# A change to a kernel

A Trainium2 kernel in raw Bass for eight cores. Each change is traced through the code before it is run; then its result is given, and at the end why.

## The inputs

From the reference program:

~~~python
kernel_name = 'mk_seq_postln_d1_jaxref_2048_18c506'
~~~

The reference program's inputs, by name, type and shape, before any split over the cores:

~~~text
L0_attn_x: float32 [2, 4096, 2048]
L0_attn_wq: float32 [2048, 2048]
L0_attn_wk: float32 [2048, 2048]
L0_attn_wv: float32 [2048, 2048]
L0_attn_wo: float32 [2048, 2048]
L0_attn_fq1_w: float32 [128, 128]
L0_attn_fq1_b: float32 [128]
L0_attn_fq2_w: float32 [128, 128]
L0_attn_fq2_b: float32 [128]
L0_attn_fk1_w: float32 [128, 128]
L0_attn_fk1_b: float32 [128]
L0_attn_fk2_w: float32 [128, 128]
L0_attn_fk2_b: float32 [128]
L0_attn_norm_w: float32 [128]
L0_ffn_W_g: float32 [8192, 2048]
L0_ffn_W_u: float32 [8192, 2048]
L0_ffn_W_d: float32 [2048, 8192]
~~~

## The kernel

This version passes the check below. Parts that the changes do not touch are left out, as marked.

~~~python
import contextlib
import numpy as np
import concourse.bass as bass
import concourse.mybir as mybir
from concourse.bass_utils import run_bass_kernel_spmd
F32 = mybir.dt.float32
BF16 = mybir.dt.bfloat16
AF = mybir.ActivationFunctionType
ALU = mybir.AluOpType
AX = mybir.AxisListType
H, DK, D, T, R, NCORE = 16, 128, 2048, 1024, 8192, 8
SCALE = float(DK) ** -0.5
G = 4
NCH = 8
OWN = 6
NT = G * NCH
MAGIC = 1.5 * 2.0 ** 23
NR = R // 128
RING = 5
PRING = 10
def jk(n, h):
    g, c = divmod(n, NCH)
    return 40 * g + (4 * c if c <= OWN else 32) + h
def jq(n, h):
    return jk(n, h) + 4
def nsu(g, i):
    return 13 * g + i
def build_nc():
    nc = bass.Bass("TRN2", target_bir_lowering=False)
    def din(name, shape):
        return nc.dram_tensor(name, shape, F32, kind="ExternalInput").ap()
# ... lines 32 to 42 left out
    out = nc.dram_tensor("out", [8, 128, D], F32, kind="ExternalOutput").ap()
    root = contextlib.ExitStack()
    with root:
        base = -(-nc.sbuf_base // 64) * 64
        def at(name, kib, ncols, dtype):
            return nc.alloc_sbuf_tensor_at(name, [128, ncols], dtype, offset=base + int(kib * 1024))
        PS = [root.enter_context(nc.psum_tensor(f"ps{i}", [128, 512], F32)) for i in range(8)]
        def sem(name):
            return root.enter_context(nc.semaphore(name))
        fT = [at(f"fT{i}", 0.25 * i, 128, BF16) for i in range(4)]
        mask4 = at("mask4", 1, 512, BF16)
        bc = at("bc", 2, 5, F32)
        eps5 = at("eps5", 2.0625, 1, F32)
        eps8 = at("eps8", 2.125, 1, F32)
        mag = at("mag", 2.1875, 1, F32)
        ssq = [at(f"ssq{i}", 2.25 + 0.0625 * i, 4, F32) for i in range(2)]
        srt = [at(f"srt{i}", 2.375 + 0.0625 * i, 4, F32) for i in range(2)]
        rst = [at(f"rst{i}", 2.5 + 0.0625 * i, 4, F32) for i in range(2)]
        st = [at(f"st{i}", 2.75 + 0.25 * i, 24, F32) for i in range(2)]
        mv = [at(f"mv{i}", 3.25 + 0.0625 * i, 2, F32) for i in range(2)]
        sd = [at(f"sd{i}", 3.375 + 0.0625 * i, 1, F32) for i in range(2)]
        rs = [at(f"rs{i}", 3.5 + 0.0625 * i, 1, F32) for i in range(2)]
# ... lines 65 to 71 left out
        nm = [at(f"nm{i}", 4.5 + 0.0625 * i, 1, F32) for i in range(2)]
        ox = at("ox", 6, 8 * 2048, BF16)
        oxv = ox[:, :].rearrange("p (t j c) -> p t j c", j=16, c=128)
# ... lines 75 to 88 left out
        iot = at("iot", 194, 512, F32)
# ... lines 90 to 94 left out
        wob = [at(f"wob{j}", wo_at[j // 4] + 4 * (j % 4), 2048, BF16) for j in range(H)]
        acc_at = [70, 78, 102, 110, 158, 134, 142, 150]
        acc = [at(f"acc{t}", acc_at[t], D, F32) for t in range(8)]
        tq = at("tq", 194, D, F32)
        qb = [at("qb0", 202, D, BF16), at("qb1", 166, D, BF16)]
# ... lines 100 to 109 left out
        c_dv = sem("c_dv")
        d_f = [sem(f"d_f{i}") for i in range(4)]
# ... lines 112 to 134 left out
        v_or = sem("v_or")
        d_ot = [sem(f"d_ot{s}") for s in range(2)]
        v_nw = sem("v_nw")
        d_wo = [sem(f"d_wo{j}") for j in range(H)]
        d_xr = [sem(f"d_xr{t}") for t in range(8)]
        p_wo = sem("p_wo")
        v_u = sem("v_u")
        v_st = sem("v_st")
        v_mv = sem("v_mv")
        a_sd = sem("a_sd")
        v_sm = sem("v_sm")
        v_y = sem("v_y")
        a_s2 = sem("a_s2")
        a_t = sem("a_t")
        v_cl = sem("v_cl")
        v_q = sem("v_q")
        d_xq = [sem(f"d_xq{t}") for t in range(8)]
        d_g = [sem(f"d_g{s}") for s in range(RING)]
        d_u = [sem(f"d_u{s}") for s in range(RING)]
# ... lines 154 to 163 left out
        v_n = sem("v_n")
        a_n = sem("a_n")
        d_out = sem("d_out")
        def ups(lo, hi):
            for rt in range(lo, hi):
                if rt < 3:
                    if rt == 0:
                        for half in range(2):
                            for r in range(3):
                                yield 3 * half + r, r, half
                    continue
                for half in range(2):
                    yield 2 * rt + half, rt, half
        def up_done(rt):
            return 3 + rt + 1 if rt < 3 else 2 * rt + 2
        block = root.enter_context(nc.Block())
        @block.tensor
        def _(e):
            def xq_(n, q):
                return xs[n % 3][q][:, :].rearrange("p (d t) -> p d t", t=512)
            def headchain(n, h, w, dsem, bank):
                g = n // NCH
                e.wait_ge(dsem[h], 16 * (g + 1))
                wv_ = w[h][:, :].rearrange("p (d e) -> p d e", e=128)
                for q in range(4):
                    e.wait_ge(d_x[n % 3][q], 16 * (n // 3 + 1))
                    for i in range(4):
                        dt = 4 * q + i
                        m = e.matmul(PS[bank][:, :], wv_[:, dt, :], xq_(n, q)[:, i, :],
                                     start=(dt == 0), stop=(dt == 15))
                m.then_inc(p_kq, 1)
            def K(n, h):
                if h >= 2:
                    e.wait_ge(v_kb, jk(n, h - 2) + 1)
                elif n > 0:
                    if n % NCH == 7 or n % NCH == 0:
                        e.wait_ge(v_kb, jq(n - 1, 2 + h) + 1)
                    else:
                        e.wait_ge(a_v, 4 * (n - 1) + 3 + h)
                headchain(n, h, wkb, d_wk, h % 2)
            def Q(n, h):
                if h >= 2:
                    e.wait_ge(v_kb, jq(n, h - 2) + 1)
                else:
                    e.wait_ge(a_v, 4 * n + 3 + h)
                headchain(n, h, wqb, d_wq, h % 2)
            def V(n, tt):
                g = n // NCH
                if tt >= 2:
                    e.wait_ge(a_v, 4 * n + tt - 1)
                else:
                    e.wait_ge(v_kb, jk(n, 2 + tt) + 1)
                for q in range(4):
                    e.wait_ge(d_wv[q], 16 * (g + 1))
                    wv_ = wvb[q][:, :].rearrange("p (d e) -> p d e", e=512)
                    for i in range(4):
                        dt = 4 * q + i
                        m = e.matmul(PS[tt % 2][:, :], xq_(n, q)[:, i, tt * 128:(tt + 1) * 128],
                                     wv_[:, i, :], start=(dt == 0), stop=(dt == 15))
                m.then_inc(p_v, 1)
            def F(j, which):
                e.wait_ge(v_kb, j + 1)
                if j > 0:
                    e.wait_ge(a_t1, j)
                e.matmul(PS[2][:, :], fT[which][:, :], kb[j % 3][:, :],
                         start=True, stop=True).then_inc(p_f1, 1)
                if j > 0:
                    e.wait_ge(v_pr, j)
                e.matmul(PS[3][:, :], fT[which + 1][:, :], kb[j % 3][:, :],
                         start=True, stop=True).then_inc(p_f2, 1)
            def SU(n, tiles, first):
                g = n // NCH
                s = n % 3
                for t in tiles:
                    for h in range(4):
                        m = e.matmul(PS[4 + g % 2][:, h * 128:(h + 1) * 128], ktv[s][:, h, t, :],
                                     vtv[s][:, t, h * 128:(h + 1) * 128],
                                     start=(first and t == 0 and h == 0), stop=(h == 3),
                                     skip_group_check=True)
                m.then_inc(p_su, 1)
            def SUchunk(n):
                g = n // NCH
                e.wait_ge(d_kt[n % 3], 16 * (n // 3 + 1))
                e.wait_ge(a_v, 4 * n + 4)
                if n % NCH == 0 and g >= 2:
                    e.wait_ge(a_sb, 8 * (g - 2) + 8)
                SU(n, range(4), n % NCH == 0)
            def SC(g, i):
                n = g * NCH + OWN + i // 4
                t, k = i % 4, 8 * g + i
                e.wait_ge(v_pr, jq(n, 3) + 1)
                if k > 0:
                    e.wait_ge(v_ms, k)
                for h in range(4):
                    m = e.matmul(PS[6][:, h * 128:(h + 1) * 128], kfv[n % 3][:, h, t, :],
                                 q2v[n % 2][:, h, t, :], start=(h == 0), stop=(h == 3))
                m.then_inc(p_sc, 1)
            def OU(g, i):
                n = g * NCH + OWN + i // 4
                t, k = i % 4, 8 * g + i
                e.wait_ge(v_ms, k + 1)
                e.wait_ge(a_sb, k + 1)
                e.wait_ge(a_v, 4 * n + 4)
                if k > 0:
                    e.wait_ge(v_or, k)
                for h in range(4):
                    o_ = PS[7][:, h * 128:(h + 1) * 128]
                    e.matmul(o_, ms[k % 2][:, h * 128:(h + 1) * 128],
                             vtv[n % 3][:, t, h * 128:(h + 1) * 128],
                             start=(h == 0), stop=False)
                    m = e.matmul(o_, q2v[n % 2][:, h, t, :], sbf[k % 2][:, h * 128:(h + 1) * 128],
                                 start=False, stop=(h == 3))
                m.then_inc(p_o, 1)
                if i < 7:
                    e.wait_ge(d_kt[n % 3], 16 * (n // 3 + 1))
                    SU(n, [t], False)
            for i in range(4):
                e.wait_ge(d_f[i], 16)
            for n in range(NT):
                g, c = divmod(n, NCH)
                K(n, 0)
                if n > 0 and (c == 7 or c == 0):
                    F(jq(n - 1, 3), 0)
                if c == 1 and g > 0:
# ... lines 288 to 295 left out
                F(jk(n, 1), 2)
                if c == 0 and g > 0:
                    OU(g - 1, 4)
                    SC(g - 1, 5)
                K(n, 3)
                F(jk(n, 2), 2)
                if 0 < c <= OWN:
                    SUchunk(n - 1)
                if c == 7:
                    OU(g, 0)
                    SC(g, 1)
                V(n, 0)
                F(jk(n, 3), 2)
                if c == 0 and g > 0:
# ... lines 310 to 314 left out
                    SC(g, 2)
                V(n, 2)
                if c == 0 and g > 0:
                    OU(g - 1, 6)
                    SC(g - 1, 7)
                V(n, 3)
                if c == 7:
                    OU(g, 2)
                    SC(g, 3)
                if c >= OWN:
                    Q(n, 0)
                    Q(n, 1)
                    F(jq(n, 0), 0)
                    if c == 7:
                        OU(g, 3)
                    Q(n, 2)
                    F(jq(n, 1), 0)
                    Q(n, 3)
                    F(jq(n, 2), 0)
            def wo_part(tt, os_, lo, hi):
                for jt in range(lo, hi):
                    e.wait_ge(d_wo[jt], 16)
                    m = e.matmul(PS[os_][:, :], oxv[:, tt, jt, :],
                                 wob[jt][:, os_ * 512:(os_ + 1) * 512],
                                 start=(jt == 0), stop=(jt == 15))
                if hi == 16:
                    m.then_inc(p_wo, 1)
            def wo_first(tt, os_):
                if tt > 0:
                    e.wait_ge(v_u, 4 * (tt - 1) + os_ + 1)
                e.wait_ge(v_nw, 16 + tt + 1)
                wo_part(tt, os_, 0, 12)
            def wo_last(tt):
                e.wait_ge(v_nw, 24 + tt + 1)
                for os_ in range(4):
                    wo_part(tt, os_, 12, 16)
            last = jq(NT - 1, 3)
            e.wait_ge(v_kb, last)
            wo_first(0, 0)
            F(last, 0)
# ... lines 355 to 367 left out
            for tt in range(1, 8):
                for os_ in range(4):
                    wo_first(tt, os_)
                    if tt == 1 and os_ == 1:
                        OU(3, 7)
                wo_last(tt)
            def up(k, rt, half):
                s = rt % RING
                if k < 6:
                    for t in range(4 * half, 4 * half + 4):
                        e.wait_ge(d_xq[t], 16)
                if k < 4:
                    e.wait_ge(v_u, 32)
                for ps, ring, sg_, dn, pd in ((k % 2, gb, a_gs, a_g, p_g), (2 + k % 2, ub, a_us, v_p, p_u)):
                    w_ = ring[s][:, :].rearrange("p (d r) -> p d r", r=128)
                    e.wait_ge(sg_, rt + 1)
                    if k >= 2:
                        e.wait_ge(dn, k - 1)
                    for dt in range(16):
                        m = e.matmul(PS[ps][:, :], w_[:, dt, :], oxv[:, 4 * half:4 * half + 4, dt, :],
                                     start=(dt == 0), stop=(dt == 15))
                    m.then_inc(pd, 1)
            def down(rg, os_, tt, i):
                if i >= 4:
                    e.wait_ge(v_a, i - 3)
                for r in range(8):
                    m = e.matmul(PS[4 + i % 4][:, :], pb[(8 * rg + r) % PRING][:, tt * 128:(tt + 1) * 128],
                                 dbv[os_][:, r, :], start=(r == 0), stop=(r == 7))
                m.then_inc(p_d, 1)
            def down_group(rg):
                e.wait_ge(v_p, up_done(8 * rg + 7))
                if rg == 0:
                    e.wait_ge(v_or, 32)
                for a in range(32):
                    os_, tt = (a // 8, a % 8) if rg < 7 else (a % 4, a // 4)
                    e.wait_ge(a_ds, 4 * rg + os_ + 1)
                    down(rg, os_, tt, 32 * rg + a)
# ... lines 405 to 412 left out
        def _(e):
            def evac(j, bank):
                e.wait_ge(p_kq, j + 1)
                if j >= 3:
                    e.wait_ge(p_f2, j - 2)
                e.tensor_copy(kb[j % 3][:, :], PS[bank][:, :]).then_inc(v_kb, 1)
            def product(j, b2, dst):
                e.wait_ge(p_f2, j + 1)
                e.wait_ge(a_t1, j + 1)
                e.scalar_tensor_tensor(dst, PS[3][:, :], bc[:, b2:b2 + 1], t1[j % 2][:, :],
                                       op0=ALU.add, op1=ALU.mult).then_inc(v_pr, 1)
            def kproduct(n, h):
                if h == 0 and n >= 3:
                    e.wait_ge(d_kt[n % 3], 16 * (n // 3))
                    if n % NCH in (1, 2):
                        e.wait_ge(p_sc, 8 * (n // NCH) - (4 if n % NCH == 1 else 0))
                product(jk(n, h), 3, kfm[n % 3][:, h * 512:(h + 1) * 512])
            def qproduct(n, h):
                g = n // NCH
                if h == 0 and g > 0:
                    e.wait_ge(p_o, 8 * (g - 1) + (4 if n % NCH == OWN else 8))
                product(jq(n, h), 1, q2[n % 2][:, h * 512:(h + 1) * 512])
            def mask(g, i):
                k = 8 * g + i
                e.wait_ge(p_sc, k + 1)
                if k >= 2:
                    e.wait_ge(p_o, k - 1)
                e.tensor_tensor(ms[k % 2][:, :], PS[6][:, :], mask4[:, :], op=ALU.mult).then_inc(v_ms, 1)
            def sums(g, i):
                k = 8 * g + i
                e.wait_ge(a_sq, k + 1)
                e.reduce_sum(ssq[k % 2][:, :], sq[:, :].rearrange("p (h e) -> p h e", e=128),
                             axis=AX.X).then_inc(v_sq, 1)
            def scale(g, i):
                k = 8 * g + i
                e.wait_ge(a_sr, k + 1)
                e.reciprocal(rst[k % 2][:, :], srt[k % 2][:, :]).then_inc(v_rs, 1)
                e.wait_ge(v_rs, k + 1)
                if k >= 2:
                    e.wait_ge(d_ot[k % 2], 16 * (k // 2))
                e.tensor_tensor(orm[k % 2][:, :].rearrange("p (h e) -> p h e", e=128),
                                PS[7][:, :].rearrange("p (h e) -> p h e", e=128),
                                rst[k % 2][:, :].unsqueeze(2).to_broadcast([128, 4, 128]),
                                op=ALU.mult).then_inc(v_or, 1)
            def normw(g, i):
                k = 8 * g + i
                o_ = oxv[:, i, 4 * g:4 * g + 4, :]
                e.wait_ge(d_ot[k % 2], 16 * (k // 2 + 1))
                e.tensor_scalar(o_, o_, bc[:, 4:5], None, op0=ALU.mult).then_inc(v_nw, 1)
            e.wait_ge(c_po, 1)
            e.tensor_scalar(mask4[:, :], iot[:, :], 0.0, None, op0=ALU.is_ge).then_inc(c_dv, 1)
            e.wait_ge(d_c, 16)
            e.tensor_scalar(bc[:, 0:1], bc[:, 0:1], SCALE, None, op0=ALU.mult).then_inc(c_dv, 1)
            e.wait_ge(c_dv, 2)
            for n in range(NT):
                g, c = divmod(n, NCH)
                evac(jk(n, 0), 0)
                if n > 0 and (c == 7 or c == 0):
                    qproduct(n - 1, 3)
                if c == 1 and g > 0:
                    normw(g - 1, 6)
                    sums(g - 1, 7)
                evac(jk(n, 1), 1)
                if c == 1 and g > 0:
                    scale(g - 1, 7)
                kproduct(n, 0)
                if c == 7:
                    mask(g, 0)
                if c == 0 and g > 0:
                    mask(g - 1, 4)
                    normw(g - 1, 3)
                evac(jk(n, 2), 0)
                kproduct(n, 1)
                if c == 1 and g > 0:
                    normw(g - 1, 7)
                if c == 0 and g > 0:
                    sums(g - 1, 4)
                    mask(g - 1, 5)
                evac(jk(n, 3), 1)
                if c == 0 and g > 0:
                    scale(g - 1, 4)
                kproduct(n, 2)
                if c == 7:
                    sums(g, 0)
                    mask(g, 1)
                kproduct(n, 3)
                if c == 7:
                    scale(g, 0)
                if c == 0 and g > 0:
                    normw(g - 1, 4)
                    sums(g - 1, 5)
                    mask(g - 1, 6)
                    scale(g - 1, 5)
                if c == 7:
                    sums(g, 1)
                    mask(g, 2)
                    scale(g, 1)
                    normw(g, 0)
                if c == 0 and g > 0:
                    normw(g - 1, 5)
                    sums(g - 1, 6)
                    mask(g - 1, 7)
                    scale(g - 1, 6)
                if c == 7:
                    sums(g, 2)
                    mask(g, 3)
                    scale(g, 2)
                    normw(g, 1)
                if c >= OWN:
                    evac(jq(n, 0), 0)
                    evac(jq(n, 1), 1)
                    qproduct(n, 0)
                    if c == 7:
                        sums(g, 3)
                    evac(jq(n, 2), 0)
                    if c == 7:
                        scale(g, 3)
                        normw(g, 2)
                    qproduct(n, 1)
                    evac(jq(n, 3), 1)
                    qproduct(n, 2)
            def resid(tt, os_):
                i = 4 * tt + os_
                r = tt % 2
                u_ = acc[tt][:, os_ * 512:(os_ + 1) * 512]
                e.wait_ge(p_wo, i + 1)
                if os_ == 0:
                    e.wait_ge(d_xr[tt], 16)
                e.tensor_tensor(u_, PS[os_][:, :], u_, op=ALU.add).then_inc(v_u, 1)
                e.wait_ge(v_u, i + 1)
                if tt >= 2 and os_ == 0:
                    e.wait_ge(v_mv, tt - 1)
                e.bn_stats(st[r][:, os_ * 6:(os_ + 1) * 6], u_).then_inc(v_st, 1)
            SM = 5
            def stats(tt):
                r = tt % 2
                e.wait_ge(v_st, 4 * tt + 4)
                if tt >= 2:
                    e.wait_ge(a_sd, tt - 1)
                e.bn_aggr(mv[r][:, :], st[r][:, :]).then_inc(v_mv, 1)
            def quant1(tt):
                r = tt % 2
                b = SM * tt
                e.wait_ge(a_sd, tt + 1)
                e.reciprocal(rs[r][:, :], sd[r][:, :]).then_inc(v_sm, 1)
                e.wait_ge(v_sm, b + 1)
                e.tensor_scalar(acc[tt][:, :], acc[tt][:, :], mv[r][:, 0:1], rs[r][:, :],
                                op0=ALU.subtract, op1=ALU.mult).then_inc(v_y, 1)
                if tt >= 2:
                    e.wait_ge(a_s2, tt - 1)
                e.tensor_scalar(vy[r][:, :], mv[r][:, 1:2], rs[r][:, :], rs[r][:, :],
                                op0=ALU.mult, op1=ALU.mult).then_inc(v_sm, 1)
                e.wait_ge(v_y, tt + 1)
                e.reduce_max(am[r][:, :], acc[tt][:, :], axis=AX.X,
                             apply_absolute_value=True).then_inc(v_sm, 1)
                e.wait_ge(v_sm, b + 3)
                e.reciprocal(ra[r][:, :], am[r][:, :]).then_inc(v_sm, 1)
                e.wait_ge(v_sm, b + 4)
                if tt >= 2:
                    e.wait_ge(a_t, tt - 1)
                e.tensor_scalar(qs[r][:, :], ra[r][:, :], 127.0, None, op0=ALU.mult).then_inc(v_sm, 1)
            def quant2(tt):
                r = tt % 2
                e.wait_ge(a_s2, tt + 1)
                e.reciprocal(rs2[r][:, :], sd2[r][:, :]).then_inc(v_cl, 1)
                e.wait_ge(v_cl, 3 * tt + 1)
                e.tensor_scalar(ds_[r][:, :], am[r][:, :], rs2[r][:, :], 1.0 / 127.0,
                                op0=ALU.mult, op1=ALU.mult).then_inc(v_cl, 1)
                e.wait_ge(a_t, tt + 1)
                e.tensor_scalar(tq[:, :], tq[:, :], MAGIC - 128.0, MAGIC + 127.0,
                                op0=ALU.max, op1=ALU.min).then_inc(v_cl, 1)
                e.wait_ge(v_cl, 3 * tt + 3)
                if tt >= 2:
                    e.wait_ge(d_xq[tt - 2], 16)
                e.tensor_scalar(qb[r][:, :], tq[:, :], MAGIC, ds_[r][:, :],
                                op0=ALU.subtract, op1=ALU.mult).then_inc(v_q, 1)
            qproduct(NT - 1, 3)
            mask(3, 4)
            normw(3, 3)
            sums(3, 4)
            mask(3, 5)
            scale(3, 4)
            sums(3, 5)
            mask(3, 6)
            scale(3, 5)
            normw(3, 4)
            for os_ in range(4):
                resid(0, os_)
            sums(3, 6)
            mask(3, 7)
            scale(3, 6)
            normw(3, 5)
            stats(0)
            sums(3, 7)
            scale(3, 7)
            normw(3, 6)
            quant1(0)
            normw(3, 7)
            for tt in range(1, 8):
                for os_ in range(2):
                    resid(tt, os_)
                quant2(tt - 1)
                for os_ in range(2, 4):
                    resid(tt, os_)
                stats(tt)
                quant1(tt)
            quant2(7)
            def mul(k, rt, half):
                s = rt % PRING
                e.wait_ge(p_u, k + 1)
                e.wait_ge(a_g, k + 1)
                if rt >= PRING and half == 0:
                    e.wait_ge(p_d, 32 * ((rt - PRING) // 8 + 1))
                e.tensor_tensor(pb[s][:, half * 512:(half + 1) * 512], PS[2 + k % 2][:, :],
                                sg[k % 2][:, :], op=ALU.mult).then_inc(v_p, 1)
            def add(rg, os_, tt, i):
                o_ = acc[tt][:, os_ * 512:(os_ + 1) * 512]
                e.wait_ge(p_d, i + 1)
                e.tensor_tensor(o_, PS[4 + i % 4][:, :], o_, op=ALU.add).then_inc(v_a, 1)
            e.wait_ge(p_wo, 32)
            for rg in range(8):
                for k, rt, half in ups(8 * rg + (1 if rg > 0 else 0), 8 * rg + 8):
                    mul(k, rt, half)
                if rg < 7:
                    for k, rt, half in ups(8 * rg + 8, 8 * rg + 9):
                        mul(k, rt, half)
                if rg == 0:
                    e.wait_ge(a_t, 8)
                else:
                    e.wait_ge(v_a, 32 * rg)
                for a in range(32):
                    os_, tt = (a // 8, a % 8) if rg < 7 else (a % 4, a // 4)
                    add(rg, os_, tt, 32 * rg + a)
                    if rg == 7:
                        e.wait_ge(v_a, 32 * rg + a + 1)
                        if tt >= 2 and os_ == 0:
                            e.wait_ge(v_n, 7 * (tt - 2) + 5)
                        e.bn_stats(st[tt % 2][:, os_ * 6:(os_ + 1) * 6],
                                   acc[tt][:, os_ * 512:(os_ + 1) * 512]).then_inc(v_n, 1)
                        if os_ == 3:
                            r = tt % 2
                            b = 7 * tt
                            e.wait_ge(v_n, b + 4)
                            if tt >= 2:
                                e.wait_ge(a_n, 2 * (tt - 2) + 1)
                            e.bn_aggr(mv[r][:, :], st[r][:, :]).then_inc(v_n, 1)
                            e.wait_ge(a_n, 2 * tt + 1)
                            e.reciprocal(rs[r][:, :], sd[r][:, :]).then_inc(v_n, 1)
                            e.wait_ge(v_n, b + 6)
                            e.scalar_tensor_tensor(nm[r][:, :], mv[r][:, 0:1], -1.0, rs[r][:, :],
                                                   op0=ALU.mult, op1=ALU.mult).then_inc(v_n, 1)
        @block.scalar
        def _(e):
            def bias1(j, b1, scale):
                e.wait_ge(p_f1, j + 1)
                if j >= 2:
                    e.wait_ge(v_pr, j - 1)
                e.activation(t1[j % 2][:, :], PS[2][:, :], AF.Identity, bias=bc[:, b1:b1 + 1],
                             scale=scale).then_inc(a_t1, 1)
            def kbias(n, h):
                bias1(jk(n, h), 2, 1.0)
            def qbias(n, h):
                bias1(jq(n, h), 0, SCALE)
            def vevac(n, tt):
                e.wait_ge(p_v, 4 * n + tt + 1)
                if tt == 0 and n >= 3:
# ... lines 679 to 684 left out
                    else:
                        e.wait_ge(p_o, 8 * g + 8)
                e.copy(vtm[n % 3][:, tt * 512:(tt + 1) * 512], PS[tt % 2][:, :]).then_inc(a_v, 1)
            def cast(g, i):
                k = 8 * g + i
                e.wait_ge(p_su, nsu(g, 6 + i))
                if k >= 2:
                    e.wait_ge(p_o, k - 1)
                e.copy(sbf[k % 2][:, :], PS[4 + g % 2][:, :]).then_inc(a_sb, 1)
            def square(g, i):
                k = 8 * g + i
                e.wait_ge(p_o, k + 1)
                if k > 0:
                    e.wait_ge(v_sq, k)
                e.activation(sq[:, :], PS[7][:, :], AF.Square).then_inc(a_sq, 1)
            def roots(g, i):
                k = 8 * g + i
                e.wait_ge(v_sq, k + 1)
                if k >= 2:
                    e.wait_ge(v_rs, k - 1)
                e.activation(srt[k % 2][:, :], ssq[k % 2][:, :], AF.Sqrt, bias=eps5[:, :],
                             scale=1.0 / DK).then_inc(a_sr, 1)
            def o_tail(g, i):
                square(g, i)
                roots(g, i)
                if i < 7:
                    cast(g, i + 1)
            e.wait_ge(c_po, 4)
            e.wait_ge(c_dv, 2)
            for n in range(NT):
                g, c = divmod(n, NCH)
                if n > 0 and (c == 7 or c == 0):
                    qbias(n - 1, 3)
                if c == 1 and g > 0:
                    o_tail(g - 1, 7)
# ... lines 720 to 749 left out
            o_tail(3, 5)
            o_tail(3, 6)
            def dev(tt):
                r = tt % 2
                e.wait_ge(v_mv, tt + 1)
                e.activation(sd[r][:, :], mv[r][:, 1:2], AF.Sqrt, bias=eps5[:, :]).then_inc(a_sd, 1)
            def dev2(tt):
                r = tt % 2
                e.wait_ge(v_sm, 5 * tt + 2)
                if tt >= 2:
                    e.wait_ge(v_cl, 3 * (tt - 2) + 1)
                e.activation(sd2[r][:, :], vy[r][:, :], AF.Sqrt, bias=eps8[:, :]).then_inc(a_s2, 1)
                e.wait_ge(v_sm, 5 * tt + 5)
                if tt > 0:
                    e.wait_ge(v_q, tt)
                e.activation(tq[:, :], acc[tt][:, :], AF.Identity, bias=mag[:, :],
                             scale=qs[r][:, :]).then_inc(a_t, 1)
            def signs(rt):
                s = rt % RING
                e.wait_ge(d_g[s], 16 * (rt // RING + 1))
                e.sign(gb[s][:, :], gb[s][:, :]).then_inc(a_gs, 1)
                e.wait_ge(d_u[s], 16 * (rt // RING + 1))
                e.sign(ub[s][:, :], ub[s][:, :]).then_inc(a_us, 1)
            def dsigns(k):
                e.wait_ge(d_d[k % 4], 16 * (k // 4 + 1))
                e.sign(db[k % 4][:, :], db[k % 4][:, :]).then_inc(a_ds, 1)
            dev(0)
            o_tail(3, 7)
            dev2(0)
            for tt in range(1, 8):
                dev(tt)
                dev2(tt)
                if tt in (4, 5):
                    signs(tt - 4)
            def silu(k):
                e.wait_ge(p_g, k + 1)
                if k >= 2:
                    e.wait_ge(v_p, k - 1)
                e.activation(sg[k % 2][:, :], PS[k % 2][:, :], AF.Silu).then_inc(a_g, 1)
            signs(2)
            for k in range(2 * NR):
                silu(k)
                if k % 2 == 1:
                    rt = (k - 1) // 2 + 3
                    if rt < NR:
                        signs(rt)
                    if (k // 2) % 2 == 0:
                        dsigns(k // 4)
            for tt in range(8):
                r = tt % 2
                e.wait_ge(v_n, 7 * tt + 5)
                e.activation(sd[r][:, :], mv[r][:, 1:2], AF.Sqrt, bias=eps5[:, :]).then_inc(a_n, 1)
                e.wait_ge(v_n, 7 * tt + 7)
                e.activation(acc[tt][:, :], acc[tt][:, :], AF.Identity, bias=nm[r][:, :],
                             scale=rs[r][:, :]).then_inc(a_n, 1)
        @block.gpsimd
        def _(e):
            def load(dst, src, sem_):
                e.dma_start(out=dst, in_=src).then_inc(sem_, 16)
            def xload(n):
                if n >= 3:
                    m = n - 3
                    if m % NCH >= OWN:
                        e.wait_ge(p_kq, jq(m, 3) + 1)
                    else:
                        e.wait_ge(p_v, 4 * m + 4)
                for q in range(4):
                    load(xs[n % 3][q][:, :], xT[n % NCH, q], d_x[n % 3][q])
            def kload(g, h):
                if g > 0:
                    e.wait_ge(p_kq, jk(8 * g - 1, h) + 1)
                load(wkb[h][:, :], wk[4 * g + h], d_wk[h])
            def qload(g):
                for h in range(4):
                    if g > 0:
                        e.wait_ge(p_kq, jq(8 * g - 1, h) + 1)
                    load(wqb[h][:, :], wq[4 * g + h], d_wq[h])
            def vload(g):
                if g > 0:
                    e.wait_ge(p_v, 4 * (8 * g - 1) + 4)
                for q in range(4):
                    load(wvb[q][:, :], wv[g, q], d_wv[q])
# ... lines 832 to 855 left out
            def woload(j):
                load(wob[j][:, :], wo[j], d_wo[j])
# ... lines 858 to 878 left out
            for s in range(2):
                e.wait_ge(d_ot[s], 256)
            e.wait_ge(v_or, 32)
            def guload(rt):
                s = rt % RING
                if rt >= RING:
                    o = rt - RING
                    k = 3 + o if o < 3 else 2 * o + 1
                    e.wait_ge(p_u, k + 1)
                load(gb[s][:, :], wg[rt], d_g[s])
                load(ub[s][:, :], wu[rt], d_u[s])
            def dload(k):
                rg, os_ = divmod(k, 4)
                if rg > 0:
                    e.wait_ge(p_d, 32 * (rg - 1) + 8 * (os_ + 1))
                load(db[os_][:, :], wd[rg, os_], d_d[os_])
# ... lines 895 to 900 left out
            dload(1)
            e.wait_ge(v_q, 8)
            dload(2)
            dload(3)
            for rt in range(5, NR):
                guload(rt)
                rg, r = divmod(rt, 8)
                if rg > 0 and r >= 4:
                    dload(4 * rg + r - 4)
            for tt in range(8):
                e.wait_ge(a_n, 2 * tt + 2)
                e.dma_start(out=out[tt], in_=acc[tt][:, :]).then_inc(d_out, 16)
            e.wait_ge(d_out, 128)
        @block.sync
        def _(e):
            def ktr(n):
                e.wait_ge(v_pr, jk(n, 3) + 1)
                if n >= 3:
                    g, c = divmod(n - 3, NCH)
                    if c < OWN:
                        e.wait_ge(p_su, nsu(g, c) + 1)
                    else:
                        e.wait_ge(p_su, nsu(g, 10 if c == OWN else 13))
                e.dma_start_transpose(out=ktm[n % 3][:, :].rearrange("p (b d) -> p b d", d=128),
                                      in_=kfm[n % 3][:, :]).then_inc(d_kt[n % 3], 16)
            def otr(g, i):
                k = 8 * g + i
                e.wait_ge(v_or, k + 1)
                e.dma_start_transpose(out=oxv[:, i, 4 * g:4 * g + 4, :],
                                      in_=orm[k % 2][:, :]).then_inc(d_ot[k % 2], 16)
            for n in range(NT):
                g, c = divmod(n, NCH)
                if c == 1 and g > 0:
                    otr(g - 1, 7)
                if c == 0 and g > 0:
                    otr(g - 1, 4)
                ktr(n)
                if c == 0 and g > 0:
                    otr(g - 1, 5)
                    otr(g - 1, 6)
                if c == 7:
                    for i in range(4):
                        otr(g, i)
            for i in range(4, 8):
                otr(3, i)
            for tt in range(8):
                e.wait_ge(v_q, tt + 1)
                e.wait_ge(p_wo, 4 * tt + 4)
                e.dma_start_transpose(out=oxv[:, tt, :, :], in_=qb[tt % 2][:, :]).then_inc(d_xq[tt], 16)
    return nc
_NC_CACHE = None
def kernel(L0_attn_x, L0_attn_wq, L0_attn_wk, L0_attn_wv, L0_attn_wo,
           L0_attn_fq1_w, L0_attn_fq1_b, L0_attn_fq2_w, L0_attn_fq2_b,
           L0_attn_fk1_w, L0_attn_fk1_b, L0_attn_fk2_w, L0_attn_fk2_b,
           L0_attn_norm_w, L0_ffn_W_g, L0_ffn_W_u, L0_ffn_W_d):
    def a32(a):
        return np.asarray(a, dtype=np.float32)
    def lay(a):
        return np.ascontiguousarray(a)
    def heads(w):
        w = a32(w)
        n = w.shape[0] // 128
        return lay(w.reshape(n, 128, 16, 128).transpose(0, 3, 2, 1)).reshape(n, 128, 2048)
    def quarters(w):
        w = a32(w)
        n = w.shape[0] // 512
        return lay(w.reshape(n, 512, 4, 4, 128).transpose(0, 2, 4, 3, 1)).reshape(n, 4, 128, 2048)
    x = a32(L0_attn_x)
    wd = a32(L0_ffn_W_d)
    ws = {
        "wk": heads(L0_attn_wk), "wq": heads(L0_attn_wq), "wv": quarters(L0_attn_wv),
        "wo": lay(a32(L0_attn_wo).T).reshape(H, 128, D),
        "wg": heads(L0_ffn_W_g), "wu": heads(L0_ffn_W_u),
        "wd": lay(wd.reshape(4, 512, 8, 8, 128).transpose(2, 0, 4, 3, 1)).reshape(8, 4, 128, 4096),
        "fw": lay(np.stack([a32(a).T for a in (L0_attn_fq1_w, L0_attn_fq2_w,
                                               L0_attn_fk1_w, L0_attn_fk2_w)])),
        "cols": lay(np.stack([a32(a) for a in (L0_attn_fq1_b, L0_attn_fq2_b, L0_attn_fk1_b,
                                               L0_attn_fk2_b, L0_attn_norm_w)], axis=1)),
    }
    in_maps = []
    for c in range(NCORE):
        b, q = c // 4, c % 4
        n = T * (q + 1)
        xkv = np.zeros((4 * T, D), dtype=np.float32)
        xkv[4 * T - n:] = x[b, :n]
        m = {"xT": quarters(xkv), "xr": lay(x[b, q * T:(q + 1) * T]).reshape(8, 128, D)}
        m.update(ws)
        in_maps.append(m)
    global _NC_CACHE
    if _NC_CACHE is None:
        _NC_CACHE = build_nc()
    res = run_bass_kernel_spmd(_NC_CACHE, in_maps, core_ids=list(range(NCORE)))
    outa = np.empty((2, 4096, D), dtype=np.float32)
    for c in range(NCORE):
        b, q = c // 4, c % 4
        outa[b, q * T:(q + 1) * T] = res.results[c]["out"].reshape(T, D)
    return outa
~~~

## The check

Each version is built for the chip and then run in the instruction-level simulator with its race detector on. The run must end, and the outputs must be finite and agree with the reference within bounds. A version can fail by a data race, a semaphore race, a deadlock, NaN or inf, wrong values, a read of memory that it has not written, or a refusal by the build. The simulator fills memory that was never written with NaN and refuses most reads of bytes that still belong to an earlier tile. The race detector takes semaphore waits and drains, with what follows from them, as order. Queue order serves between TensorE's matmuls and transposes, except in the row-tile case below; on another engine it does not order a compute instruction's write after an earlier compute instruction's read, whatever the distance. It also counts as data races, when nothing orders them, two engines on one PSUM bank and 32-partition quadrant, reads included; two matmuls from different row tiles of one tiling mode into one bank and quadrant; and two Pool instructions in which different Q7 cores both read or both write the same 16 partitions, the cores being counted from each operand's start partition. A wait on an engine's compute instruction covers its earlier compute instructions. Most reads of SBUF or PSUM bytes last written under another tensor's name are refused, padding included.

## Change 1, to the kernel above

~~~diff
--- before.py
+++ after.py
@@ -16,6 +16,7 @@
 NT = G * NCH
 MAGIC = 1.5 * 2.0 ** 23
 NR = R // 128
+XPE = 4
 RING = 5
 PRING = 10
 def jk(n, h):
@@ -52,6 +53,7 @@
         fT = [at(f"fT{i}", 0.25 * i, 128, BF16) for i in range(4)]
         mask4 = at("mask4", 1, 512, BF16)
         bc = at("bc", 2, 5, F32)
+        ident = at("ident", 4.75, 128, BF16)
         eps5 = at("eps5", 2.0625, 1, F32)
         eps8 = at("eps8", 2.125, 1, F32)
         mag = at("mag", 2.1875, 1, F32)
@@ -144,6 +146,9 @@
         a_sd = sem("a_sd")
         v_sm = sem("v_sm")
         v_y = sem("v_y")
+        a_y = sem("a_y")
+        p_xt = sem("p_xt")
+        e_xt = [sem(f"e_xt{i}") for i in range(2)]
         a_s2 = sem("a_s2")
         a_t = sem("a_t")
         v_cl = sem("v_cl")
@@ -222,6 +227,9 @@
                                      wv_[:, i, :], start=(dt == 0), stop=(dt == 15))
                 m.then_inc(p_v, 1)
             def F(j, which):
+                if j == jk(0, 0) or j == jq(OWN, 0):
+                    e.wait_ge(d_f[which], 16)
+                    e.wait_ge(d_f[which + 1], 16)
                 e.wait_ge(v_kb, j + 1)
                 if j > 0:
                     e.wait_ge(a_t1, j)
@@ -277,8 +285,6 @@
                 if i < 7:
                     e.wait_ge(d_kt[n % 3], 16 * (n // 3 + 1))
                     SU(n, [t], False)
-            for i in range(4):
-                e.wait_ge(d_f[i], 16)
             for n in range(NT):
                 g, c = divmod(n, NCH)
                 K(n, 0)
@@ -299,8 +305,6 @@
                     SC(g - 1, 5)
                 K(n, 3)
                 F(jk(n, 2), 2)
-                if 0 < c <= OWN:
-                    SUchunk(n - 1)
                 if c == 7:
                     OU(g, 0)
                     SC(g, 1)
@@ -318,6 +322,8 @@
                     OU(g - 1, 6)
                     SC(g - 1, 7)
                 V(n, 3)
+                if 0 < c <= OWN:
+                    SUchunk(n - 1)
                 if c == 7:
                     OU(g, 2)
                     SC(g, 3)
@@ -333,7 +339,8 @@
                     F(jq(n, 2), 0)
             def wo_part(tt, os_, lo, hi):
                 for jt in range(lo, hi):
-                    e.wait_ge(d_wo[jt], 16)
+                    if tt == 0 and os_ == 0:
+                        e.wait_ge(v_nw, jt + 1)
                     m = e.matmul(PS[os_][:, :], oxv[:, tt, jt, :],
                                  wob[jt][:, os_ * 512:(os_ + 1) * 512],
                                  start=(jt == 0), stop=(jt == 15))
@@ -342,10 +349,24 @@
             def wo_first(tt, os_):
                 if tt > 0:
                     e.wait_ge(v_u, 4 * (tt - 1) + os_ + 1)
-                e.wait_ge(v_nw, 16 + tt + 1)
+                if os_ == 0:
+                    e.wait_ge(d_ot[tt % 2], 16 * ((16 + tt) // 2 + 1))
                 wo_part(tt, os_, 0, 12)
+            def xtr(tt):
+                e.wait_ge(c_dv, 3)
+                e.wait_ge(v_q, tt + 1)
+                if tt == XPE:
+                    e.wait_ge(v_or, 32)
+                for b in range(4):
+                    if tt > XPE:
+                        e.wait_ge(e_xt[b // 2], 2 * (tt - 1 - XPE) + b % 2 + 1)
+                    for j in range(4 * b, 4 * b + 4):
+                        m = e.matmul(PS[4 + b][:, (j % 4) * 128:(j % 4 + 1) * 128],
+                                     qb[tt % 2][:, j * 128:(j + 1) * 128], ident[:, :],
+                                     start=(j % 4 == 0), stop=(j % 4 == 3))
+                    m.then_inc(p_xt, 1)
             def wo_last(tt):
-                e.wait_ge(v_nw, 24 + tt + 1)
+                e.wait_ge(d_ot[tt % 2], 16 * ((24 + tt) // 2 + 1))
                 for os_ in range(4):
                     wo_part(tt, os_, 12, 16)
             last = jq(NT - 1, 3)
@@ -371,16 +392,22 @@
                     if tt == 1 and os_ == 1:
                         OU(3, 7)
                 wo_last(tt)
+                if tt > XPE:
+                    xtr(tt - 1)
             def up(k, rt, half):
                 s = rt % RING
-                if k < 6:
-                    for t in range(4 * half, 4 * half + 4):
+                if k == 0:
+                    for t in range(4):
                         e.wait_ge(d_xq[t], 16)
-                if k < 4:
-                    e.wait_ge(v_u, 32)
+                if k == 3:
+                    xtr(7)
+                    for i in range(2):
+                        e.wait_ge(e_xt[i], 2 * (8 - XPE))
                 for ps, ring, sg_, dn, pd in ((k % 2, gb, a_gs, a_g, p_g), (2 + k % 2, ub, a_us, v_p, p_u)):
                     w_ = ring[s][:, :].rearrange("p (d r) -> p d r", r=128)
                     e.wait_ge(sg_, rt + 1)
+                    if k < 2:
+                        e.wait_ge(v_u, 28 + ps + 1)
                     if k >= 2:
                         e.wait_ge(dn, k - 1)
                     for dt in range(16):
@@ -454,23 +481,21 @@
                                 PS[7][:, :].rearrange("p (h e) -> p h e", e=128),
                                 rst[k % 2][:, :].unsqueeze(2).to_broadcast([128, 4, 128]),
                                 op=ALU.mult).then_inc(v_or, 1)
-            def normw(g, i):
-                k = 8 * g + i
-                o_ = oxv[:, i, 4 * g:4 * g + 4, :]
-                e.wait_ge(d_ot[k % 2], 16 * (k // 2 + 1))
-                e.tensor_scalar(o_, o_, bc[:, 4:5], None, op0=ALU.mult).then_inc(v_nw, 1)
+            def wscale(j):
+                e.wait_ge(d_wo[j], 16)
+                e.tensor_scalar(wob[j][:, :], wob[j][:, :], bc[:, 4:5], None, op0=ALU.mult).then_inc(v_nw, 1)
             e.wait_ge(c_po, 1)
             e.tensor_scalar(mask4[:, :], iot[:, :], 0.0, None, op0=ALU.is_ge).then_inc(c_dv, 1)
+            e.tensor_scalar(ident[:, :], iot[:, 0:128], 0.0, None, op0=ALU.is_equal).then_inc(c_dv, 1)
             e.wait_ge(d_c, 16)
             e.tensor_scalar(bc[:, 0:1], bc[:, 0:1], SCALE, None, op0=ALU.mult).then_inc(c_dv, 1)
-            e.wait_ge(c_dv, 2)
+            e.wait_ge(c_dv, 3)
             for n in range(NT):
                 g, c = divmod(n, NCH)
                 evac(jk(n, 0), 0)
                 if n > 0 and (c == 7 or c == 0):
                     qproduct(n - 1, 3)
                 if c == 1 and g > 0:
-                    normw(g - 1, 6)
                     sums(g - 1, 7)
                 evac(jk(n, 1), 1)
                 if c == 1 and g > 0:
@@ -480,11 +505,8 @@
                     mask(g, 0)
                 if c == 0 and g > 0:
                     mask(g - 1, 4)
-                    normw(g - 1, 3)
                 evac(jk(n, 2), 0)
                 kproduct(n, 1)
-                if c == 1 and g > 0:
-                    normw(g - 1, 7)
                 if c == 0 and g > 0:
                     sums(g - 1, 4)
                     mask(g - 1, 5)
@@ -499,7 +521,6 @@
                 if c == 7:
                     scale(g, 0)
                 if c == 0 and g > 0:
-                    normw(g - 1, 4)
                     sums(g - 1, 5)
                     mask(g - 1, 6)
                     scale(g - 1, 5)
@@ -507,9 +528,7 @@
                     sums(g, 1)
                     mask(g, 2)
                     scale(g, 1)
-                    normw(g, 0)
-                if c == 0 and g > 0:
-                    normw(g - 1, 5)
+                if c == 0 and g > 0:
                     sums(g - 1, 6)
                     mask(g - 1, 7)
                     scale(g - 1, 6)
@@ -517,7 +536,6 @@
                     sums(g, 2)
                     mask(g, 3)
                     scale(g, 2)
-                    normw(g, 1)
                 if c >= OWN:
                     evac(jq(n, 0), 0)
                     evac(jq(n, 1), 1)
@@ -527,9 +545,14 @@
                     evac(jq(n, 2), 0)
                     if c == 7:
                         scale(g, 3)
-                        normw(g, 2)
                     qproduct(n, 1)
+                    if n == NT - 1:
+                        for j in range(4):
+                            wscale(j)
                     evac(jq(n, 3), 1)
+                    if n == NT - 1:
+                        for j in range(4, 8):
+                            wscale(j)
                     qproduct(n, 2)
             def resid(tt, os_):
                 i = 4 * tt + os_
@@ -554,15 +577,17 @@
                 r = tt % 2
                 b = SM * tt
                 e.wait_ge(a_sd, tt + 1)
+                if tt >= 2:
+                    e.wait_ge(a_y, tt - 1)
                 e.reciprocal(rs[r][:, :], sd[r][:, :]).then_inc(v_sm, 1)
                 e.wait_ge(v_sm, b + 1)
-                e.tensor_scalar(acc[tt][:, :], acc[tt][:, :], mv[r][:, 0:1], rs[r][:, :],
-                                op0=ALU.subtract, op1=ALU.mult).then_inc(v_y, 1)
+                e.scalar_tensor_tensor(nm[r][:, :], mv[r][:, 0:1], -1.0, rs[r][:, :],
+                                       op0=ALU.mult, op1=ALU.mult).then_inc(v_y, 1)
                 if tt >= 2:
                     e.wait_ge(a_s2, tt - 1)
                 e.tensor_scalar(vy[r][:, :], mv[r][:, 1:2], rs[r][:, :], rs[r][:, :],
                                 op0=ALU.mult, op1=ALU.mult).then_inc(v_sm, 1)
-                e.wait_ge(v_y, tt + 1)
+                e.wait_ge(a_y, tt + 1)
                 e.reduce_max(am[r][:, :], acc[tt][:, :], axis=AX.X,
                              apply_absolute_value=True).then_inc(v_sm, 1)
                 e.wait_ge(v_sm, b + 3)
@@ -571,6 +596,11 @@
                 if tt >= 2:
                     e.wait_ge(a_t, tt - 1)
                 e.tensor_scalar(qs[r][:, :], ra[r][:, :], 127.0, None, op0=ALU.mult).then_inc(v_sm, 1)
+            def xcopy(tt):
+                if tt >= XPE:
+                    for b in range(2, 4):
+                        e.wait_ge(p_xt, 4 * (tt - XPE) + b + 1)
+                        e.tensor_copy(oxv[:, tt, 4 * b:4 * b + 4, :], PS[4 + b][:, :]).then_inc(e_xt[1], 1)
             def quant2(tt):
                 r = tt % 2
                 e.wait_ge(a_s2, tt + 1)
@@ -582,38 +612,43 @@
                 e.tensor_scalar(tq[:, :], tq[:, :], MAGIC - 128.0, MAGIC + 127.0,
                                 op0=ALU.max, op1=ALU.min).then_inc(v_cl, 1)
                 e.wait_ge(v_cl, 3 * tt + 3)
-                if tt >= 2:
+                if tt >= 2 and tt - 2 < XPE:
                     e.wait_ge(d_xq[tt - 2], 16)
+                elif tt >= 2:
+                    e.wait_ge(p_xt, 4 * (tt - 2 - XPE) + 4)
                 e.tensor_scalar(qb[r][:, :], tq[:, :], MAGIC, ds_[r][:, :],
                                 op0=ALU.subtract, op1=ALU.mult).then_inc(v_q, 1)
+            for j in range(8, 12):
+                wscale(j)
             qproduct(NT - 1, 3)
             mask(3, 4)
-            normw(3, 3)
             sums(3, 4)
             mask(3, 5)
             scale(3, 4)
             sums(3, 5)
             mask(3, 6)
             scale(3, 5)
-            normw(3, 4)
+            for j in range(12, 16):
+                wscale(j)
             for os_ in range(4):
                 resid(0, os_)
             sums(3, 6)
             mask(3, 7)
             scale(3, 6)
-            normw(3, 5)
             stats(0)
             sums(3, 7)
             scale(3, 7)
-            normw(3, 6)
             quant1(0)
-            normw(3, 7)
             for tt in range(1, 8):
                 for os_ in range(2):
                     resid(tt, os_)
-                quant2(tt - 1)
+                if tt < 7:
+                    quant2(tt - 1)
                 for os_ in range(2, 4):
                     resid(tt, os_)
+                if tt == 7:
+                    quant2(6)
+                xcopy(tt - 1)
                 stats(tt)
                 quant1(tt)
             quant2(7)
@@ -633,6 +668,8 @@
             for rg in range(8):
                 for k, rt, half in ups(8 * rg + (1 if rg > 0 else 0), 8 * rg + 8):
                     mul(k, rt, half)
+                    if k == 2:
+                        xcopy(7)
                 if rg < 7:
                     for k, rt, half in ups(8 * rg + 8, 8 * rg + 9):
                         mul(k, rt, half)
@@ -661,6 +698,9 @@
                             e.wait_ge(v_n, b + 6)
                             e.scalar_tensor_tensor(nm[r][:, :], mv[r][:, 0:1], -1.0, rs[r][:, :],
                                                    op0=ALU.mult, op1=ALU.mult).then_inc(v_n, 1)
+                            if tt == 7:
+                                e.tensor_scalar(acc[7][:, 0:1024], acc[7][:, 0:1024], mv[r][:, 0:1],
+                                                rs[r][:, :], op0=ALU.subtract, op1=ALU.mult).then_inc(v_n, 1)
         @block.scalar
         def _(e):
             def bias1(j, b1, scale):
@@ -710,7 +750,7 @@
                 if i < 7:
                     cast(g, i + 1)
             e.wait_ge(c_po, 4)
-            e.wait_ge(c_dv, 2)
+            e.wait_ge(c_dv, 3)
             for n in range(NT):
                 g, c = divmod(n, NCH)
                 if n > 0 and (c == 7 or c == 0):
@@ -753,6 +793,11 @@
                 r = tt % 2
                 e.wait_ge(v_mv, tt + 1)
                 e.activation(sd[r][:, :], mv[r][:, 1:2], AF.Sqrt, bias=eps5[:, :]).then_inc(a_sd, 1)
+            def yrow(tt):
+                r = tt % 2
+                e.wait_ge(v_y, tt + 1)
+                e.activation(acc[tt][:, :], acc[tt][:, :], AF.Identity, bias=nm[r][:, :],
+                             scale=rs[r][:, :]).then_inc(a_y, 1)
             def dev2(tt):
                 r = tt % 2
                 e.wait_ge(v_sm, 5 * tt + 2)
@@ -770,15 +815,23 @@
                 e.sign(gb[s][:, :], gb[s][:, :]).then_inc(a_gs, 1)
                 e.wait_ge(d_u[s], 16 * (rt // RING + 1))
                 e.sign(ub[s][:, :], ub[s][:, :]).then_inc(a_us, 1)
+            def xcopy(tt):
+                if tt >= XPE:
+                    for b in range(2):
+                        e.wait_ge(p_xt, 4 * (tt - XPE) + b + 1)
+                        e.copy(oxv[:, tt, 4 * b:4 * b + 4, :], PS[4 + b][:, :]).then_inc(e_xt[0], 1)
             def dsigns(k):
                 e.wait_ge(d_d[k % 4], 16 * (k // 4 + 1))
                 e.sign(db[k % 4][:, :], db[k % 4][:, :]).then_inc(a_ds, 1)
             dev(0)
             o_tail(3, 7)
+            yrow(0)
             dev2(0)
             for tt in range(1, 8):
                 dev(tt)
+                yrow(tt)
                 dev2(tt)
+                xcopy(tt - 1)
                 if tt in (4, 5):
                     signs(tt - 4)
             def silu(k):
@@ -789,6 +842,8 @@
             signs(2)
             for k in range(2 * NR):
                 silu(k)
+                if k == 2:
+                    xcopy(7)
                 if k % 2 == 1:
                     rt = (k - 1) // 2 + 3
                     if rt < NR:
@@ -800,7 +855,8 @@
                 e.wait_ge(v_n, 7 * tt + 5)
                 e.activation(sd[r][:, :], mv[r][:, 1:2], AF.Sqrt, bias=eps5[:, :]).then_inc(a_n, 1)
                 e.wait_ge(v_n, 7 * tt + 7)
-                e.activation(acc[tt][:, :], acc[tt][:, :], AF.Identity, bias=nm[r][:, :],
+                lo = 0 if tt < 7 else 1024
+                e.activation(acc[tt][:, lo:], acc[tt][:, lo:], AF.Identity, bias=nm[r][:, :],
                              scale=rs[r][:, :]).then_inc(a_n, 1)
         @block.gpsimd
         def _(e):
@@ -907,10 +963,6 @@
                 rg, r = divmod(rt, 8)
                 if rg > 0 and r >= 4:
                     dload(4 * rg + r - 4)
-            for tt in range(8):
-                e.wait_ge(a_n, 2 * tt + 2)
-                e.dma_start(out=out[tt], in_=acc[tt][:, :]).then_inc(d_out, 16)
-            e.wait_ge(d_out, 128)
         @block.sync
         def _(e):
             def ktr(n):
@@ -943,10 +995,18 @@
                         otr(g, i)
             for i in range(4, 8):
                 otr(3, i)
-            for tt in range(8):
+            for tt in range(XPE):
                 e.wait_ge(v_q, tt + 1)
                 e.wait_ge(p_wo, 4 * tt + 4)
                 e.dma_start_transpose(out=oxv[:, tt, :, :], in_=qb[tt % 2][:, :]).then_inc(d_xq[tt], 16)
+            for tt in range(7):
+                e.wait_ge(a_n, 2 * tt + 2)
+                e.dma_start(out=out[tt], in_=acc[tt][:, :]).then_inc(d_out, 16)
+            e.wait_ge(v_n, 57)
+            e.dma_start(out=out[7][:, 0:1024], in_=acc[7][:, 0:1024]).then_inc(d_out, 16)
+            e.wait_ge(a_n, 16)
+            e.dma_start(out=out[7][:, 1024:2048], in_=acc[7][:, 1024:2048]).then_inc(d_out, 16)
+            e.wait_ge(d_out, 144)
     return nc
 _NC_CACHE = None
 def kernel(L0_attn_x, L0_attn_wq, L0_attn_wk, L0_attn_wv, L0_attn_wo,
~~~

### Trace

1. The diff in order.
- `XPE = 4`; `ident` at 4.75 KiB; new semaphores `a_y`, `p_xt`, `e_xt[2]`.
- `F` takes over the `d_f` waits; `SUchunk(n - 1)` moves behind `V(n, 3)`.
- `wo_part`, `wo_first`, `wo_last`: waits become `v_nw` per head (first tile) and `d_ot`.
- `xtr` on TensorE, banks 4-7. `up`: `d_xq` for tiles 0-3, `v_u` per bank, `xtr(7)` at k = 3.
- `normw` (on `oxv`) becomes `wscale` (on `wob`); `c_dv` now ends at 3.
- `quant1` writes `nm`, and ScalarE `yrow` normalises `acc`. `xcopy` runs on VectorE (banks 6, 7) and ScalarE (4, 5); `quant2(6)` moves.
- Tail: half of `acc[7]` is done on VectorE; the output DMAs move to sync, `d_out` 144.

2. `ident`: 128 bf16 is 256 bytes, 4.75 to 5.0 KiB. `nm` ends below 4.63 and `ox` starts at 6. The seven left-out lines before `nm` lie between the printed 3.5 and 4.5 entries. It is `iot == 0` over the first 128 columns, where `mask4` is `iot >= 0`; with 128-column blocks of column minus partition that is the identity. `iot`'s fill is left out. VectorE and ScalarE now wait `c_dv` 3, and `xtr` waits 3. Any left-out wait on `c_dv` cannot be judged.

3. `F`: the first which = 2 call is j = jk(0,0) = 0 and waits `d_f[2]`, `d_f[3]`. The first which = 0 call is jq(6,0), since Q starts at c = 6, and it waits `d_f[0]`, `d_f[1]`. Both come before the matmuls.

4. `SUchunk`: does the later issue break a consumer? For c = 1..6 the `p_su` order is unchanged: chunks 0..5, then the seven tiles of OU 0..6. `ktr(n)` needs chunk n-3, issued in iteration n-2. `cast(g,0)` waits `p_su` 13g+6, which now arrives after V(6,3). V(6,2) needs `a_v` from ScalarE, so a cast queued ahead of vevac(6,0) would form a cycle. ScalarE's order there is left out; the printed consumer, OU(g,0) at c = 7, needs no such early cast.

5. `wscale`: `wob[j]` holds head j's 128 dims on partitions, and `normw` scaled the same contraction index on `oxv`'s partitions, so the product is the same up to bf16 rounding. Can it block? At `wscale(0)` VectorE has evacuated jq(31,2), so Q(31,3) can run and `p_kq` can reach its end. F(jq(31,2)) needs `v_pr` of qproduct(31,1), which is earlier on VectorE. `wo_first(0,0)` on TensorE needs `v_nw` 1..12; wscale(8..11) comes before qproduct(31,3), which needs F(last), issued after that. No cycle shows. Before the change, TensorE already needed `d_wo[0..11]` ahead of F(last). The left-out loads could only hurt through waits on the last evacuation or products.

6. `wo_last(0)` waits `v_nw` 13..16, given after scale(3,5). TensorE must then issue OU(3,5) and SC(3,6) before `wo_last(0)`. That order is left out; resid(0) being queued behind scale(3,5) and mask(3,6) on VectorE fits it.

7. Are the `d_ot` waits exact? For tt = 3, k = 19: `d_ot[1]` ≥ 16*10, the tenth odd transpose. Could two DMAs in flight share the count? scale(k) waits `16 * (k // 2)` first, so each semaphore has one in flight. Heads 0..11 of tile tt use k = tt, 8+tt, 16+tt, all of one parity, so the wait covers all three.

8. `quant1` and `yrow`. The `rs` write waits `a_y` tt-1, so yrow(tt-2) has read `rs[r]` and `nm[r]`. The `nm` write waits `v_sm` b+1. yrow waits `v_y` tt+1, which covers the resid writes and bn_stats reads of `acc[tt]`. reduce_max waits `a_y` tt+1, and dev2's `tq` pass waits `v_sm` 5tt+5, behind that reduce. `mv[r]` is rewritten two tiles later; the wait `v_sm` b+3 covers both VectorE readers and `a_y` follows `dev`. (x - m)r equals x·r + (-m·r).

9. `xtr` is lhsT = `qb` block [token, feature] against `ident`, giving [feature, token]: the layout `oxv[:, tt, j, :]` wants. In each bank only j % 4 = 0 has start; the PSUM page of the Trainium skill says start clears the bank's bits, so later columns overwrite. SC uses the same flags. Is the first use of banks 4-7 safe? xtr(4) follows OU(3,7), which waited `a_sb` 32 and `v_ms` 32; `v_or` 32 covers bank 7, and sums' wait on `a_sq` covers square.

10. `e_xt` counts: xtr(5), b = 3 waits `e_xt[1]` ≥ 2; xtr(7), b = 0 waits `e_xt[0]` ≥ 5, b = 1 waits 6. Each semaphore has one incrementing engine, 2 per tile, 8 in all, as up(3) asks. Overwriting `oxv[:, 4]` in xcopy(4): `p_xt` covers wo_last(4) before it on TensorE.

11. Deadlock by hand, tt = 5: VectorE resid(5,0..1), quant2(4), resid(5,2..3), xcopy(4) waiting `p_xt` 3. TensorE reaches xtr(4) after wo_last(5), with `v_q` 5 given. ScalarE's xcopy(4) follows dev2(5), which needs quant1(5), behind VectorE's own xcopy(4); that needs only xtr(4), which waits on no `e_xt`. tt = 7: xtr(6) needs ScalarE's xcopy(5), done in iteration 6, and `v_q` 7 from quant2(6), which waits on nothing beyond wo_last(7). Last: up(0..2) use tiles 0-3 only; silu(2) and mul(2) precede both xcopy(7), and up(3) issues xtr(7), whose `v_q` 8 comes before the muls. It proceeds.

12. `qb` reuse: quant2(5) waits `d_xq[3]`, quant2(6) `p_xt` 4, quant2(7) `p_xt` 8: xtr(5). In `up`, k = 0 uses banks 0 and 2 (`v_u` 29, 31), k = 1 banks 1 and 3 (30, 32), each the resid that read that bank. Down reuses banks 4-7 only after up(3)'s `e_xt` waits. A left-out wait on `d_xq[4..7]` would hang; the printed lines hold none.

13. xcopy operands: output [128,4,128], input [128,512], equal element counts. PSUM fp32 to SBUF bf16 is legal on both engines. The Trainium skill does not say whether the builder compares shapes.

14. Tail: `v_n` for tile 7 goes 50..56, then 57 for the new op. It follows the waits b+4 (bn_stats reads) and b+6 (`rs`). ScalarE takes columns 1024 and up, disjoint. `a_n` reaches 16. Nine DMAs make 144.

15. The riskiest access is the PSUM reuse in xtr and xcopy, closed by `e.wait_ge(e_xt[b // 2], ...)` and `v_or` 32. What remains is the left-out queue orders of steps 4-6 and the shape question. No printed line gives a fault, so a pass is expected, with a deadlock as the likeliest alternative.

Verdict before the run: it passes the check (chance of passing: 80 in 100).

### Result

The version passed the check. It also gave the right result on a Trainium2 chip.

## Why change 1 passed

A near version deadlocked:

~~~text
DeadlockException: Deadlock detected!
simulate(): machine quiescent with 5 timeline(s) still parked — deadlock:
  Core 0: DVE waits for PE, PE waits for DVE.
  Core 0: DVE is stuck at I-17478 (EventSemaphore, just before kernel.py:449): p_f2 (Sem134) is 159 and must be >= 160. PE I-8282 (Matmult, kernel.py:240) would add 1, but comes 12 instructions after I-8270, where PE is stuck.
  Core 0: PE is stuck at I-8270 (EventSemaphore, just before kernel.py:344): v_nw (Sem154) is 8 and must be >= 9. DVE I-17482 (TensorScalarPtr, kernel.py:486) would add 1, but comes 4 instructions after I-17478, where DVE is stuck; 7 more instructions would add to it.
[cut]
~~~

From that version to this one:

~~~diff
--- before.py
+++ after.py
@@ -619,7 +619,7 @@
                 e.tensor_scalar(qb[r][:, :], tq[:, :], MAGIC, ds_[r][:, :],
                                 op0=ALU.subtract, op1=ALU.mult).then_inc(v_q, 1)
-            qproduct(NT - 1, 3)
             for j in range(8, 12):
                 wscale(j)
+            qproduct(NT - 1, 3)
             mask(3, 4)
             sums(3, 4)
@@ -653,5 +653,4 @@
                 quant1(tt)
             quant2(7)
-            xcopy(7)
             def mul(k, rt, half):
                 s = rt % PRING
@@ -670,4 +669,6 @@
                 for k, rt, half in ups(8 * rg + (1 if rg > 0 else 0), 8 * rg + 8):
                     mul(k, rt, half)
+                    if k == 2:
+                        xcopy(7)
                 if rg < 7:
                     for k, rt, half in ups(8 * rg + 8, 8 * rg + 9):
@@ -839,8 +840,9 @@
                     e.wait_ge(v_p, k - 1)
                 e.activation(sg[k % 2][:, :], PS[k % 2][:, :], AF.Silu).then_inc(a_g, 1)
-            xcopy(7)
             signs(2)
             for k in range(2 * NR):
                 silu(k)
+                if k == 2:
+                    xcopy(7)
                 if k % 2 == 1:
                     rt = (k - 1) // 2 + 3
~~~

The easiest place to break was the ring between TensorE and VectorE around the first output projection. TensorE runs `wo_first(0, 0)` before `F(last, 0)`, and `wo_part` there waits `e.wait_ge(v_nw, jt + 1)` for jt 0 to 11. VectorE's `qproduct(NT - 1, 3)` waits `p_f2` for the product that `F(last, 0)` makes. So all of `wscale` 0 to 11 must be queued on VectorE ahead of that qproduct. The lines `for j in range(8, 12): wscale(j)` placed before `qproduct(NT - 1, 3)` do this.

The near version had them the other way round. The message shows it: `v_nw` is 8 and must be 9 at TensorE's I-8270, while VectorE stands at I-17478 on `p_f2` 159 of 160, and each increment lies behind the other engine's wait. The deciding rule comes from code and message: an engine stopped at a wait issues nothing behind it.

The second move concerns `xcopy(7)`. `xtr(7)` is issued only at k = 3 of `up`. ScalarE's `xcopy(7)` before all `silu`, or VectorE's before all `mul`, would wait for `p_xt` while `up` k = 2 needs `a_g` and `v_p` of at least 1 (`e.wait_ge(dn, k - 1)`). After silu(2) and mul(2) the ring is open. That ring alone was not run, since the first deadlock stopped the near version earlier.

The trace in hindsight. The forecast was right. Step 5 decided it: it placed wscale(8..11) before qproduct(31,3) and saw that the latter needs `F(last, 0)`, issued after `wo_first(0,0)`. Step 11 closed the other ring, noting that silu(2) and mul(2) come before xcopy(7). Recounted: `v_nw` 12 for the first part, `e_xt` 8 each, `v_n` 57 and `d_out` 144 all hold. Steps 2, 4, 5, 6 and 12 left something to unprinted lines: `iot`'s fill, ScalarE's cast order, the `wob` loads, the OU(3,5) order, a possible `d_xq` wait. The pass settles these, and the shape doubt of step 13, for this build.

To carry over. When scaling moves from one operand to another and its wait moves with it, list what the waiting engine still has to issue behind that wait, and check that the scaling engine queues every awaited increment before it waits for any of those.
